# A change to a kernel

A Trainium2 kernel in raw Bass for eight cores. Each change is traced through the code before it is run; then its result is given, and at the end why.

## The inputs

From the reference program:

~~~python
kernel_name = 'mk_recurrent_d1_jaxref_1024_37c899'
~~~

The reference program's inputs, by name, type and shape, before any split over the cores:

~~~text
L0_attn_input_sequence: float32 [8, 2048, 1024]
L0_attn_steps_raw: float32 [256]
L0_attn_G_raw: float32 [256]
L0_attn_A_raw: float32 [256]
L0_attn_B_mat: float32 [256, 1024, 2]
L0_attn_C_mat: float32 [1024, 256, 2]
L0_attn_D_vec: float32 [1024]
L0_ffn_gate_w: float32 [16, 1024]
L0_ffn_gate_bias: float32 [16]
L0_ffn_gate_proj: float32 [16, 1408, 1024]
L0_ffn_up_proj: float32 [16, 1408, 1024]
L0_ffn_down_proj: float32 [16, 1024, 1408]
L0_ffn_shared_gate_w: float32 [2816, 1024]
L0_ffn_shared_up_w: float32 [2816, 1024]
L0_ffn_shared_down_w: float32 [1024, 2816]
~~~

## The kernel

This version passes the check below. Parts that the changes do not touch are left out, as marked.

~~~python
import numpy as np
import ml_dtypes
from contextlib import ExitStack
import concourse.bass as bass
import concourse.mybir as mybir
from concourse.bass_utils import run_bass_kernel_spmd
F32 = mybir.dt.float32
BF16 = mybir.dt.bfloat16
I32 = mybir.dt.int32
AF = mybir.ActivationFunctionType
ALU = mybir.AluOpType
AX = mybir.AxisListType
H = 1024
# ... lines 14 to 21 left out
IC = 11
NO = 18
K = 4
N0 = 8
NR = 47
N1 = N0 + NR
NST = N1 + 8
M0, M1, MT = 2 * N0, 2 * N1, 2 * NST
# ... lines 30 to 37 stand in the diff
FAR = 4000
CF = {}
_o = 0
for _nm, _w in (("ident", 128), ("tril", 128), ("gwT", 128), ("bias", 16),
                ("prm", 6), ("iota", NR), ("iok", 16), ("l16", 256),
# ... lines 43 to 46 left out
SMALL = ("steps", "Sv", "rS", "alpha", "m12", "m21", "m22", "ap2", "det", "beta",
         "rbeta", "n11", "n12", "n21", "n22", "sig2", "s1", "s2", "gr", "ar")
NP = 6
DL = 1
# ... lines 51 to 53 left out
WS = 8
NTI = M1 - M0
SIDE = 4
SIDE2 = 12
def build_nc():
    nc = bass.Bass("TRN2", target_bir_lowering=False)
    x_d = nc.dram_tensor("x", [L, H], F32, kind="ExternalInput")
    out_d = nc.dram_tensor("out", [L, H], F32, kind="ExternalOutput")
    bT_d = nc.dram_tensor("bT", [H, 2 * P], F32, kind="ExternalInput")
# ... lines 63 to 74 stand in the diff
    def sem(name):
        return es.enter_context(nc.semaphore(name))
# ... lines 77 to 79 left out
    def at(name, cols, dt, off):
        return nc.alloc_sbuf_tensor_at(name, [128, cols], dt, offset=off)
# ... lines 82 to 89 left out
        def put(self, name, cols, dt):
            return at(name, cols, dt, self.take(cols * size[dt]))
    R = Region(BASE, TOP)
    wset = R.put("wset", S, BF16)
# ... lines 94 to 96 left out
    xgT = [R.put(f"xgT{i}", 2 * H, BF16) for i in range(2)]
# ... lines 98 to 107 left out
    prm = {nm: R.put("p_" + nm, 2, F32) for nm in SMALL}
    zre = R.put("zre", 4, F32)
    zim = R.put("zim", 4, F32)
    q4 = [R.put(f"q4_{i}", 4, F32) for i in range(4)]
# ... lines 112 to 114 left out
    xl1 = R.put("xl1", 4, F32)
# ... lines 116 to 120 left out
    tril = cf[:, CF["tril"]:CF["tril"] + 128]
    identb = cb[:, 0:128]
    before = cb[:, 128:256]
    onesb = cb[:, 256:384]
    iotab = cb[:, 384:512]
# ... lines 126 to 132 stand in the diff
    K22 = R.put("K22", 256, F32)
    G0 = R.pos
    G = [R.put(f"G{m}", 512, F32) for m in range(4)]
    bu_in = R.put("bu_in", 512, F32)
    xts = R.put("xts", H, BF16)
    s_o = R.put("s_o", H, BF16)
# ... lines 139 to 143 left out
    wcm = at("wcm", 1024, F32, G0 + 8192 + 2048)
# ... lines 145 to 183 left out
    sg = [RF.put(f"sg{i}", H, F32) for i in range(2)]
    ysb = [ysb0] + [at(f"ysb{1 + i}", H, F32, SG0 + 4096 * (i - 1)) for i in range(3)]
# ... lines 186 to 189 left out
    ps_y = [psum(f"ps_y{i}", 512, F32) for i in range(2)]
    ps_t = psum("ps_t", 1024, BF16)
    ps_s = psum("ps_s", 512, F32)
    ps_ln = [[ps_g[0], ps_g[1]], [ps_u[0], ps_u[1]]]
# ... lines 194 to 201 stand in the diff
    s_xt = [sem(f"s_xt{i}") for i in range(4)]
    s_xg = [sem(f"s_xg{i}") for i in range(4)]
# ... lines 204 to 214 left out
    s_pv = sem("s_pv")
    s_pa = sem("s_pa")
# ... lines 217 to 226 left out
    s_score = sem("s_score")
# ... lines 228 to 237 left out
    s_wev = sem("s_wev")
    s_tr = sem("s_tr")
    s_ev = sem("s_ev")
    s_gu = sem("s_gu")
    s_sil = sem("s_sil")
    s_m = sem("s_m")
    s_d = sem("s_d")
    s_yev = sem("s_yev")
# ... lines 246 to 249 left out
    s_recv = sem("s_recv")
    s_x2f = sem("s_x2f")
    s_x2b = sem("s_x2b")
    s_yc = sem("s_yc")
# ... lines 254 to 258 left out
            return None
        return r // 2, 3 * (r % 2) + place
# ... lines 261 to 267 stand in the diff
        return s_ld[b], 16 * NSUB[b] * (min(n, N1) - N0 + 1)
    def x_landed(m):
        routed = [i for i in range(m % 4, m + 1, 4) if M0 <= i < M1]
        if M0 <= m < M1:
# ... lines 272 to 275 left out
    with nc.Block() as block:
        @block.sync
        def _(sync):
# ... lines 279 to 287 left out
            def load_x(m, tt):
                sync.wait_ge(s_xst[tt % 2], 16 * (tt // 2 + 1))
                if m >= 4:
                    sync.wait_ge(s_tr, m - 3)
                sync.dma_start(out=xt[m % 4][:, :],
                               in_=xn_d[tt * 128:(tt + 1) * 128, :]
                               ).then_inc(s_xt[m % 4], 16)
            def store_y(m):
                sync.wait_ge(s_yev, half(m, 1) + 1)
# ... lines 297 to 315 left out
            for m in range(4):
                load_x(m, m)
            for n in range(NST + DL):
# ... lines 319 to 326 stand in the diff
                        out=Dbc[:, :], in_=bass.AP(dvec_d, 0, [[0, 128], [1, H]])
                    ).then_inc(s_dld, 16)
                for t in range(2):
                    if n < N0:
# ... lines 331 to 335 left out
                ci = r // 2
                if r % 2 == 0 and 0 <= ci <= NCH + 1:
                    if 2 <= ci:
                        sync.wait_ge(s_recv, 5 * (ci - 1))
                        sync.dma_start(out=sdr_d[(ci - 2) * 128:(ci - 1) * 128, :],
                                       in_=s_o[:, :]).then_inc(s_sst, 16)
                    if ci < NCH:
# ... lines 343 to 345 left out
                        else:
                            sync.wait_ge(s_G, ci)
# ... lines 348 to 354 left out
                nd = n - DL
# ... lines 356 to 358 left out
                if n == N1:
                    sync.wait_ge(s_sst, 16 * NCH)
                    sync.wait_ge(s_wc, 1)
                    sync.wait_ge(*y_stored(M1 - 1))
# ... lines 363 to 382 left out
            sync.wait_ge(s_out[1], 128)
        @block.gpsimd
# ... lines 385 to 391 stand in the diff
                        in_=w_d[b][j][0:128, :]).then_inc(s_w0[b], 16)
            gpsimd.dma_start(
                out=B_bf.ap().rearrange("p (h c) -> p h c", h=HC),
                in_=bT_d.ap().rearrange("(h p) c -> p h c", p=128)).then_inc(s_bld, 16)
            last_row = gpsimd.to_reg(NO * 128 - 1)
            def gather(m):
                gpsimd.wait_ge(s_tr, m - 3)
                gpsimd.indirect_dma_start(
                    out=xt[m % 4][:, :], out_offset=None, in_=xn_d[:, :],
                    in_offset=bass.IndirectOffsetOnAxis(
                        ap=idx_tok[:, m - M0:m - M0 + 1], axis=0)
                ).then_inc(s_xg[m % 4], 16)
            gpsimd.wait_ge(s_idx, 1)
            gather(M0)
            gather(M0 + 1)
            def load_block(n, b):
# ... lines 408 to 414 stand in the diff
                        gpsimd.dma_start(out=dst, in_=w_d[b][j][17 * 128:, :]
                                         ).then_inc(s_ld[b], 16)
                        continue
                    gpsimd.indirect_dma_start(
                        out=dst, out_offset=None, in_=w_d[b][j][:, :],
                        in_offset=bass.IndirectOffsetOnAxis(
                            ap=ldidx[:, n - N0:n - N0 + 1], axis=0),
                        bounds_check=last_row, oob_is_err=False
                    ).then_inc(s_ld[b], 16)
            for n in range(N0, N1 + 1 + DL):
                if n <= N1:
# ... lines 426 to 431 stand in the diff
                        if m < M1:
                            gather(m)
                    load_block(n, 2)
                if n == WS + 2:
# ... lines 436 to 440 left out
            for m in range(M1 - 4, M1):
                gpsimd.wait_ge(*y_stored(m))
            for t in range(16):
                if t >= 2:
                    gpsimd.wait_ge(s_yc, half(t - 2, 1) + 1)
# ... lines 446 to 452 left out
        def _(tensor):
# ... lines 454 to 464 left out
            for tt in range(NTT):
                tensor.wait_ge(s_xn, tt + 1)
                for rnd in range(2):
                    if tt >= 2:
                        tensor.wait_ge((s_le0, s_le1)[rnd], tt - 1)
                    for q in range(4):
                        c0 = (rnd * 4 + q) * 128
# ... lines 472 to 478 left out
            def turn_x(m):
                tensor.wait_ge(*x_landed(m))
                if m > 0:
                    tensor.wait_ge(s_ev, m)
# ... lines 483 to 485 left out
                t.then_inc(s_tr, 1)
            def gate_up(n, j):
# ... lines 488 to 495 stand in the diff
                    for m, ps in ((0, ps_g), (1, ps_u)):
                        for hc in range(HC):
                            o = CO[c] + (2 * hc + m) * CW[c] + (2 * (j % 2) + q) * 128
                            ins = tensor.matmul(
                                ps[k % 2][:, q * 256:(q + 1) * 256],
                                wset[:, o:o + 128],
# ... lines 502 to 527 stand in the diff
                if k == 0:
                    tensor.wait_ge(s_G, ci + 1)
                    if ci == 0:
                        tensor.wait_ge(s_wev, 2)
                if k == 3:
                    tensor.wait_ge(s_x2b, ci + 1)
                    if ci == 0:
                        tensor.wait_ge(s_cld, 16)
                if ci > 0 or k > 0:
                    tensor.wait_ge(s_recv, 5 * ci + k)
# ... lines 538 to 547 stand in the diff
                    else:
                        c0 = ct * H + (k - 3) * 512
                        t = tensor.matmul(ps_s[:, :], x2b[:, cs],
                                          C_bf[:, c0:c0 + 512],
                                          start=(ct == 0), stop=(ct == 3))
                t.then_inc(s_rec, 1)
            def place(n, i):
                if n < N0 and i < 2:
# ... lines 556 to 582 left out
                elif n in (TS, TS + 1):
                    tensor.wait_ge(s_hot, n - TS + 1)
                    tensor.wait_ge(s_bue, 2 * n + 2)
                    for q in range(32):
                        t = tensor.matmul(
                            ps_s[:, 0:2 * NTI], rowh[:, q * 128:(q + 1) * 128],
# ... lines 589 to 591 left out
                elif n in (WS, WS + 1) and i == 2:
                    tensor.wait_ge(s_wc, 1)
# ... lines 594 to 600 stand in the diff
                    t.then_inc(s_wt, 1)
                elif rec_stage(n, i):
# ... lines 603 to 607 left out
            for n in range(NST + DL):
                if n < NST:
                    gate_up(n, 0)
# ... lines 611 to 622 stand in the diff
                    gate_up(n, 3)
                    place(n, 0)
# ... lines 625 to 627 left out
        @block.scalar
        def _(scalar):
# ... lines 630 to 641 stand in the diff
                    scalar.wait_ge(s_sq, tt - 1)
                scalar.activation(junk[tt % 2][:, :], xs[tt][:, :],
                                  AF.Square, accum_out=ssq[:, tt:tt + 1]
                                  ).then_inc(s_sq, 1)
            def deviation(g):
                scalar.wait_ge(s_var, g + 1)
                scalar.activation(rstd[:, 2 * g:2 * g + 2], ssq[:, 2 * g:2 * g + 2],
                                  AF.Sqrt, bias=eps[:, :]).then_inc(s_sd, 1)
# ... lines 650 to 652 left out
            for tt in range(NTT):
# ... lines 654 to 656 left out
                scalar.activation(xnb[tt % 2][:, :], xs[tt][:, :],
                                  AF.Copy).then_inc(s_xnb, 1)
# ... lines 659 to 662 left out
                scalar.wait_ge(s_lt, 2 * tt + 2)
                if tt >= 2:
# ... lines 665 to 670 stand in the diff
            def silu(n, j):
                k, w = pair(n, j), 512 if j < 5 else 256
                scalar.wait_ge(s_gu, k + 1)
                if k >= 2:
                    scalar.wait_ge(s_m, k - 1)
                scalar.activation(sil[k % 2][:, 0:w], ps_g[k % 2][:, 0:w],
                                  AF.Silu).then_inc(s_sil, 1)
            def out_y(m, h):
# ... lines 679 to 686 stand in the diff
                    scalar.wait_ge(s_bust, 16 * m)
                scalar.activation(bu_sb[:, :], ps_s[:, :], AF.Copy).then_inc(s_bue, 1)
            def out_gate(t):
                scalar.wait_ge(s_yc, half(t, 1) + 1)
                scalar.activation(sg[t % 2][:, :], acc[t % 2][:, :],
                                  AF.Silu).then_inc(s_fs, 1)
            def out_x2(n):
                for i in range(3):
                    st = rec_stage(n, i)
                    if st and st[1] == 2:
                        ci = st[0]
                        scalar.wait_ge(s_x2f, ci + 1)
                        if ci > 0:
                            scalar.wait_ge(s_rec, 5 * ci)
                        scalar.activation(x2b[:, 0:256], G[0][:, 0:256], AF.Copy)
                        scalar.activation(x2b[:, 256:512], G[0][:, 256:512], AF.Copy,
                                          scale=-1.0).then_inc(s_x2b, 1)
            for n in range(NST + DL):
                nd = n - DL
                if n < NST:
                    silu(n, 0)
# ... lines 708 to 717 stand in the diff
                if n < NST:
                    silu(n, 2)
                if nd >= N1:
                    out_gate(2 * (nd - N1) + 1)
                if n < NST:
                    silu(n, 3)
                    if n < N0:
# ... lines 725 to 730 left out
        def _(vector):
            n_dve = 0
            def done(ins):
                nonlocal n_dve
                n_dve += 1
                ins.then_inc(s_dve, 1)
                vector.wait_ge(s_dve, n_dve)
            p_ = {nm: prm[nm][:, :] for nm in SMALL}
            s1, s2 = p_["s1"], p_["s2"]
            vector.memset(eps[:, :], 1e-5)
            vector.memset(S1[0][:, :], 0.0)
            vector.memset(S2[0][:, :], 0.0)
# ... lines 743 to 788 stand in the diff
            def variance(g, t):
                done(t)
                cs = slice(2 * g, 2 * g + 2)
                done(vector.tensor_scalar_mul(mean[:, cs], mean[:, cs], 1.0 / H))
                done(vector.tensor_mul(rstd[:, cs], mean[:, cs], mean[:, cs]))
                vector.wait_ge(s_sq, 2 * g + 2)
                vector.scalar_tensor_tensor(ssq[:, cs], ssq[:, cs], 1.0 / H, rstd[:, cs],
                                            ALU.mult, ALU.subtract).then_inc(s_var, 1)
            def norm(tt):
                if tt % 2 == 0:
                    cs = slice(tt, tt + 2)
# ... lines 800 to 807 left out
            for tt in range(NTT):
# ... lines 809 to 815 left out
                if tt >= 2:
# ... lines 817 to 822 stand in the diff
                return t.ap().rearrange("p (a b) -> p a b", b=n)
            def v1(t):
                return t.ap().rearrange("p (a o) -> p a o", o=1)
            def bc_in(t, cols, n):
                return bass.AP(t, 0, [[cols, 128], [1, cols], [0, n]])
            def bc_c(nm, reps, n):
                return bass.AP(cf, CF[nm], [[NCF, 128], [0, reps], [1, n]])
# ... lines 830 to 843 left out
            def routing():
                vector.wait_ge(s_score, 1)
# ... lines 846 to 890 left out
            def places():
# ... lines 892 to 894 left out
                vector.tensor_copy(slot[:, :], ps_s[:, 0:256]).then_inc(s_prev, 1)
# ... lines 896 to 952 left out
            def take_tokens(g):
                vector.wait_ge(s_tok, g + 1)
                if g == 0:
                    vector.tensor_copy(toks[:, :], ps_s[:, 0:2 * NTI]).then_inc(s_toke, 1)
                    return
                vector.wait_ge(s_toke, 1)
                vector.tensor_add(toks[:, :], toks[:, :],
                                  ps_s[:, 0:2 * NTI]).then_inc(s_toke, 1)
                vector.wait_ge(s_toke, 2)
                vector.scalar_tensor_tensor(
                    idx_tok[:, :], toks[:, NTI:2 * NTI], 128.0, toks[:, 0:NTI],
                    ALU.mult, ALU.add).then_inc(s_idx, 1)
            def loads():
# ... lines 966 to 979 left out
                done(vector.tensor_scalar(row, cnt, 128.0,
                                          cf[:, CF["pcol"]:CF["pcol"] + 1],
                                          ALU.mult, ALU.add))
# ... lines 983 to 990 left out
            def pq(t, row, c0, rows, n):
# ... lines 992 to 997 stand in the diff
                done(vector.memset(pq(Pq, 0, 0, 4, 1), 1.0))
                yield
                done(vector.memset(pq(Qq, 0, 0, 4, 1), 0.0))
                yield
                zr, zi = v1(zre), v1(zim)
                done(vector.tensor_copy(pq(Pq, 0, 1, 4, 1), zr))
                yield
                done(vector.tensor_copy(pq(Qq, 0, 1, 4, 1), zi))
# ... lines 1006 to 1008 left out
                while c < 129:
# ... lines 1010 to 1020 left out
                    d1, d2 = dd(dA, n, 4), dd(dB, n, 4)
# ... lines 1022 to 1036 left out
                d1, d2 = dd(dA, 128, 2), dd(dB, 128, 2)
# ... lines 1038 to 1052 left out
                for mi in range(4):
# ... lines 1054 to 1056 left out
                    done(vector.tensor_tensor(d1, base, c2("n11" if mi < 2 else "n21", 128),
                                              ALU.mult))
                    yield
                    done(vector.tensor_tensor(d2, base, c2("n12" if mi < 2 else "n22", 128),
                                              ALU.mult))
                    yield
                    dm = d1 if mi < 2 else d2
# ... lines 1064 to 1067 left out
                    yield
                    done(vector.tensor_tensor(d1, d1, c2("m21", 128), ALU.mult))
# ... lines 1070 to 1103 stand in the diff
            def r4(t, cols, a, b, c, o=0):
                return bass.AP(t, o, [[cols, 128], [a, 2], [b, 2], [c, 128]])
            def g4(t):
                return r4(t, 512, 256, 128, 1)
            def make_G(ci):
# ... lines 1109 to 1122 stand in the diff
                if k == 5:
                    if ci + 1 < NCH:
                        make_G(ci + 1)
                    return
                a, b = S1[ci % 2], S2[ci % 2]
                an, bn = S1[1 - ci % 2], S2[1 - ci % 2]
# ... lines 1129 to 1143 stand in the diff
                elif k == 2:
                    vector.tensor_tensor(g4(G[1]), r4(Qq, 516, 0, 129, 1),
                                         g4(ps_s), ALU.mult).then_inc(s_recv, 1)
                    done(vector.tensor_tensor(g4(G[2]), r4(K21, 256, 0, 128, 1),
                                              r4(a, 4, 2, 1, 0), ALU.mult))
                    vector.wait_ge(s_recv, 5 * ci + 3)
                    done(vector.tensor_add(G[0][:, :], G[0][:, :], G[1][:, :]))
                    done(vector.tensor_tensor(g4(G[1]), r4(K22, 256, 0, 128, 1),
                                              r4(b, 4, 2, 1, 0), ALU.mult))
                    done(vector.tensor_add(G[0][:, :], G[0][:, :], G[2][:, :]))
                    vector.tensor_add(G[0][:, :], G[0][:, :],
                                      G[1][:, :]).then_inc(s_x2f, 1)
# ... lines 1156 to 1160 left out
                    vector.wait_ge(s_x2f, ci + 1)
                    done(vector.tensor_copy(
                        v1(bn), bass.AP(G[0], 127, [[512, 128], [128, 4], [1, 1]])))
                else:
                    h = k - 3
                    hs = slice(h * 512, (h + 1) * 512)
                    if h == 0:
                        vector.wait_ge(s_xtsld, 16 * (ci + 1))
                        if ci == 0:
                            vector.wait_ge(s_dld, 16)
                        else:
                            vector.wait_ge(s_sst, 16 * ci)
                    else:
                        vector.wait_ge(s_recv, 5 * ci + k)
                    done(vector.tensor_mul(G[3][:, :], xts[:, hs], Dbc[:, hs]))
                    vector.wait_ge(s_rec, 5 * ci + k + 1)
                    vector.tensor_add(s_o[:, hs], G[3][:, :],
                                      ps_s[:, :]).then_inc(s_recv, 1)
# ... lines 1179 to 1186 left out
            def add_shared(t):
                for h in range(2):
                    hs = slice(h * 512, (h + 1) * 512)
                    vector.wait_ge(s_d, half(M1 + t, h) + 1)
                    vector.tensor_add(acc[t % 2][:, hs], acc[t % 2][:, hs],
                                      ps_y[h][:, :]).then_inc(s_yc, 1)
# ... lines 1193 to 1230 left out
            def beside_down(n):
# ... lines 1232 to 1235 left out
                elif n == TS:
                    rest(later)
                    take_tokens(0)
                    some(second, SIDE2)
                elif n == TS + 1:
                    rest(second)
                    take_tokens(1)
                elif n < WS:
                    some(powers, SIDE2)
# ... lines 1245 to 1252 stand in the diff
                elif rec_stage(n, 2):
                    recur(*rec_stage(n, 2))
# ... lines 1255 to 1257 left out
            for n in range(NST + DL):
                e = 2 * (n - DL - N1)
                for j in range(NP):
                    if j == 2:
                        if n > 0:
                            beside_down(n - 1)
# ... lines 1264 to 1276 stand in the diff
                            add_shared(e + 1)
                    if n < NST:
# ... lines 1279 to 1288 left out
def kernel(L0_attn_input_sequence, L0_attn_steps_raw, L0_attn_G_raw,
# ... lines 1290 to 1305 left out
    sd = np.asarray(L0_ffn_shared_down_w, f32).reshape(H, 2, I_E).transpose(1, 0, 2)
    d_all = np.concatenate([sd[0:1], np.asarray(L0_ffn_down_proj, f32),
                            sd[1:2]]).transpose(0, 2, 1)
    ws = {}
    c0 = 0
    for b, w in enumerate(CW + (H,)):
        if b < 3:
            gu = np.stack([g_all[:, :, c0:c0 + w], u_all[:, :, c0:c0 + w]], axis=2)
# ... lines 1314 to 1323 stand in the diff
        cf[:, CF[nm]:CF[nm] + a.shape[-1]] = a
    p = np.arange(128)
    const("ident", np.eye(128))
    const("tril", np.triu(np.ones((128, 128))))
    const("gwT", gate_w.T.reshape(HC, 128, 16).transpose(1, 0, 2).reshape(128, 128))
    const("bias", np.asarray(L0_ffn_gate_bias, f32).reshape(1, 16))
    const("prm", np.concatenate(
        [np.asarray(a, f32).reshape(2, 128).T
# ... lines 1332 to 1339 left out
    cb = np.concatenate([np.eye(128), np.triu(np.ones((128, 128)), 1),
                         np.ones((128, 128)), np.tile(p[None], (128, 1))],
# ... lines 1342 to 1350 left out
~~~

## The check

Each version is built for the chip and then run in the instruction-level simulator with its race detector on. The run must end, and the outputs must be finite and agree with the reference within bounds. A version can fail by a data race, a semaphore race, a deadlock, NaN or inf, wrong values, a read of memory that it has not written, or a refusal by the build. The simulator fills memory that was never written with NaN and refuses most reads of bytes that still belong to an earlier tile.

## Change 1, to the kernel above

~~~diff
--- before.py
+++ after.py
@@ -30,8 +30,8 @@
 CW = (512, 512, 384)
 CIC = (4, 4, 3)
 CO = (0, 8192, 16384)
-WDO = 22528
-BLK = ((0, 8192), (8192, 8192), (16384, 6144), (22528, 11264))
+WDO = (22528, 28160)
+BLK = ((0, 8192), (8192, 8192), (16384, 6144), (22528, 5632), (28160, 5632))
 S = 33792
 SUB = [[(o, min(2048, n - o)) for o in range(0, n, 2048)] for _, n in BLK]
 NSUB = [len(_s) for _s in SUB]
@@ -63,12 +63,13 @@
     cT_d = nc.dram_tensor("cT", [2 * P, H], F32, kind="ExternalInput")
     dvec_d = nc.dram_tensor("dvec", [1, H], F32, kind="ExternalInput")
     w_d = [[nc.dram_tensor(f"w{b}_{j}", [NO * 128, n], F32, kind="ExternalInput")
-            for j, (_, n) in enumerate(SUB[b])] for b in range(4)]
+            for j, (_, n) in enumerate(SUB[b])] for b in range(5)]
     cf_d = nc.dram_tensor("cf", [128, NCF], F32, kind="ExternalInput")
     cb_d = nc.dram_tensor("cb", [128, 512], BF16, kind="ExternalInput")
     xn_d = nc.dram_tensor("xn", [L, H], BF16, kind="Internal")
     bu_d = nc.dram_tensor("bu", [L, 2 * P], F32, kind="Internal")
     sdr_d = nc.dram_tensor("s", [L, H], BF16, kind="Internal")
+    xT_d = nc.dram_tensor("xT", [N0 * 128, 2 * H], BF16, kind="Internal")
     y0_d = nc.dram_tensor("y0", [L, H], F32, kind="Internal")
     ys_d = nc.dram_tensor("ys", [NR * 256, H], F32, kind="Internal")
     es = ExitStack()
@@ -126,7 +127,7 @@
     U0 = R.pos
     C_bf = R.put("C_bf", 4 * H, BF16)
     Dbc = R.put("Dbc", H, F32)
-    W = R.put("W", 4 * 256, F32)
+    W = R.put("W", 3 * 256, F32)
     Pq = R.put("Pq", 4 * 129, F32)
     Qq = R.put("Qq", 4 * 129, F32)
     K21 = R.put("K21", 256, F32)
@@ -194,8 +195,10 @@
     s_cst = sem("s_cst")
     s_x = [sem(f"s_x{i}") for i in range(8)]
     s_xst = [sem(f"s_xst{i}") for i in range(2)]
-    s_w0 = [sem(f"s_w0_{b}") for b in range(4)]
-    s_ld = [sem(f"s_ld{b}") for b in range(4)]
+    s_w0 = [sem(f"s_w0_{b}") for b in range(5)]
+    s_ld = [sem(f"s_ld{b}") for b in range(5)]
+    s_xTst = [sem(f"s_xTst{i}") for i in range(2)]
+    s_xTld = [sem(f"s_xTld{i}") for i in range(2)]
     s_bld = sem("s_bld")
     s_cld = sem("s_cld")
     s_dld = sem("s_dld")
@@ -261,7 +264,7 @@
     def pair(n, j):
         return NP * n + j
     def half(m, h):
-        return 2 * m + h
+        return 2 * m + h if m >= M1 else 4 * (m // 2) + 2 * h + m % 2
     def loaded(n, b):
         if n < N0:
             return s_w0[b], 16 * NSUB[b]
@@ -319,8 +322,19 @@
                 for m in (2 * n + 4, 2 * n + 5):
                     if m < M0:
                         load_x(m, m)
-                    if M1 <= m < MT:
-                        load_x(m, m - M1)
+                if n < N0:
+                    sync.wait_ge(s_ev, 2 * n + 2)
+                    sync.dma_start(out=xT_d[n * 128:(n + 1) * 128, :],
+                                   in_=xgT[n % 2][:, :]).then_inc(s_xTst[n % 2], 16)
+                if N1 <= n + 1 < NST:
+                    i = n + 1 - N1
+                    if i == 0:
+                        sync.wait_ge(s_xTst[0], 8 * N0)
+                        sync.wait_ge(s_xTst[1], 8 * N0)
+                    sync.wait_ge(s_gu, pair(n - 1, NP - 1) + 1)
+                    sync.dma_start(out=xgT[(n + 1) % 2][:, :],
+                                   in_=xT_d[i * 128:(i + 1) * 128, :]
+                                   ).then_inc(s_xTld[(n + 1) % 2], 16)
                 if n == WS:
                     sync.wait_ge(s_gate, NTT)
                     sync.dma_start(
@@ -385,7 +399,7 @@
         def _(gpsimd):
             for g in range(8):
                 gpsimd.wait_ge(s_x[g], 32)
-            for b in range(4):
+            for b in range(5):
                 for j, (o, w) in enumerate(SUB[b]):
                     gpsimd.dma_start(
                         out=wset[:, BLK[b][0] + o:BLK[b][0] + o + w],
@@ -408,7 +422,7 @@
                 if b < 3:
                     gpsimd.wait_ge(s_gu, pair(n - 1, 2 * b + 1) + 1)
                 else:
-                    gpsimd.wait_ge(s_d, half(2 * n - 1, 1) + 1)
+                    gpsimd.wait_ge(s_d, half(2 * n - 1, b - 3) + 1)
                 for j, (o, w) in enumerate(SUB[b]):
                     dst = wset[:, BLK[b][0] + o:BLK[b][0] + o + w]
                     if n == N1:
@@ -426,6 +440,7 @@
                     load_block(n, 0)
                 if n - DL >= N0:
                     load_block(n - DL, 3)
+                    load_block(n - DL, 4)
                 if n <= N1:
                     load_block(n, 1)
                     for m in (2 * n + 2, 2 * n + 3):
@@ -488,8 +503,10 @@
                 k, c = pair(n, j), j // 2
                 if j % 2 == 0 and (n == 0 or N0 <= n <= N1):
                     tensor.wait_ge(*loaded(n, c))
-                if j == 0:
+                if j == 0 and n < N1:
                     tensor.wait_ge(s_ev, 2 * n + 2)
+                elif j == 0:
+                    tensor.wait_ge(s_xTld[n % 2], 16 * ((n - N1) // 2 + 1))
                 if k >= 2:
                     tensor.wait_ge(s_m, k - 1)
                 for q in range(2 if j < 5 else 1):
@@ -502,26 +519,26 @@
                                 xgT[n % 2][:, hc * 256:(hc + 1) * 256],
                                 start=(hc == 0), stop=(hc == HC - 1))
                 ins.then_inc(s_gu, 1)
-            def down(n, t):
-                m = 2 * n + t
+            def down(n, t, h):
+                u = half(2 * n + t, h)
                 if t == 0:
                     if n == 0 or N0 <= n <= N1:
-                        tensor.wait_ge(*loaded(n, 3))
-                    tensor.wait_ge(s_m, pair(n, NP - 1) + 1)
-                for h in range(2):
-                    if m == 0:
-                        tensor.wait_ge(s_score, 1)
-                    elif m <= M1:
-                        tensor.wait_ge(s_yev, half(m - 1, h) + 1)
-                    else:
-                        tensor.wait_ge(s_yc, half(m - 1 - M1, h) + 1)
-                    for ic in range(IC):
-                        o = WDO + ic * H + h * 512
-                        ins = tensor.matmul(
-                            ps_y[h][:, :],
-                            act[n % 2][:, ic * 256 + t * 128:ic * 256 + (t + 1) * 128],
-                            wset[:, o:o + 512], start=(ic == 0), stop=(ic == IC - 1))
-                    ins.then_inc(s_d, 1)
+                        tensor.wait_ge(*loaded(n, 3 + h))
+                    if h == 0:
+                        tensor.wait_ge(s_m, pair(n, NP - 1) + 1)
+                if u < 2:
+                    tensor.wait_ge(s_score, 1)
+                elif u - 2 < 2 * M1:
+                    tensor.wait_ge(s_yev, u - 1)
+                else:
+                    tensor.wait_ge(s_yc, u - 1 - 2 * M1)
+                for ic in range(IC):
+                    o = WDO[h] + ic * 512
+                    ins = tensor.matmul(
+                        ps_y[u % 2][:, :],
+                        act[n % 2][:, ic * 256 + t * 128:ic * 256 + (t + 1) * 128],
+                        wset[:, o:o + 512], start=(ic == 0), stop=(ic == IC - 1))
+                ins.then_inc(s_d, 1)
             def recur(ci, k):
                 if k > 4:
                     return
@@ -538,10 +555,8 @@
                 for ct in range(4):
                     cs = slice(ct * 128, (ct + 1) * 128)
                     if k == 0:
-                        for m in range(2):
-                            t = tensor.matmul(ps_s[:, m * 4 + ct:m * 4 + ct + 1],
-                                              G[m][:, cs], tril[:, 127:128],
-                                              start=True, stop=True)
+                        t = tensor.matmul(ps_s[:, ct:ct + 1], G[0][:, cs],
+                                          tril[:, 127:128], start=True, stop=True)
                     elif k < 3:
                         t = tensor.matmul(ps_s[:, cs], G[1 + k][:, cs], tril,
                                           start=True, stop=True)
@@ -594,7 +609,7 @@
                     tensor.wait_ge(s_bue, NTT)
                     if n > WS:
                         tensor.wait_ge(s_wev, 1)
-                    for q in range(4):
+                    for q in range(4 if n == WS else 2):
                         c0 = (n - WS) * 512 + q * 128
                         t = tensor.transpose(ps_s[:, q * 128:(q + 1) * 128],
                                              wcm[:, c0:c0 + 128], ident)
@@ -611,12 +626,20 @@
                     gate_up(n, 1)
                 if n >= DL:
                     place(n - 1, 2)
-                    down(n - DL, 0)
-                if n + 1 < NST:
+                    down(n - DL, 0, 0)
+                    if n - DL < N1:
+                        down(n - DL, 1, 0)
+                    else:
+                        down(n - DL, 0, 1)
+                if n + 1 < N1:
                     turn_x(2 * n + 2)
                 if n >= DL:
-                    down(n - DL, 1)
-                if n + 1 < NST:
+                    if n - DL < N1:
+                        down(n - DL, 0, 1)
+                    else:
+                        down(n - DL, 1, 0)
+                    down(n - DL, 1, 1)
+                if n + 1 < N1:
                     turn_x(2 * n + 3)
                 if n < NST:
                     gate_up(n, 2)
@@ -630,12 +653,6 @@
             scalar.wait_ge(s_cst, 32)
             scalar.activation(prm["steps"][:, :], cf[:, CF["prm"]:CF["prm"] + 2],
                               AF.Sigmoid).then_inc(s_pa, 1)
-            scalar.wait_ge(s_pv, 1)
-            scalar.activation(prm["s2"][:, :], prm["s1"][:, :], AF.Tanh,
-                              scale=1.0 / 1.99).then_inc(s_pa, 1)
-            scalar.wait_ge(s_pv, 2)
-            scalar.activation(prm["beta"][:, :], prm["s2"][:, :],
-                              AF.Sqrt).then_inc(s_pa, 1)
             def square(tt):
                 scalar.wait_ge(s_x[tt // 2], 32)
                 if tt >= 2:
@@ -665,6 +682,14 @@
                     scalar.wait_ge(s_gate, tt - 1)
                 scalar.activation(xn_f[tt % 2][:, 512:1024], ps_ln[tt % 2][1][:, :],
                                   AF.Copy).then_inc(s_le1, 1)
+                if tt == 3:
+                    scalar.wait_ge(s_pv, 1)
+                    scalar.activation(prm["s2"][:, :], prm["s1"][:, :], AF.Tanh,
+                                      scale=1.0 / 1.99).then_inc(s_pa, 1)
+                if tt == 9:
+                    scalar.wait_ge(s_pv, 2)
+                    scalar.activation(prm["beta"][:, :], prm["s2"][:, :],
+                                      AF.Sqrt).then_inc(s_pa, 1)
             scalar.wait_ge(s_gate, NTT)
             scalar.activation(score[:, :], ps_y[0][:, 0:256],
                               AF.Sigmoid).then_inc(s_score, 1)
@@ -679,8 +704,9 @@
                 scalar.wait_ge(s_d, half(m, h) + 1)
                 if h == 0 and m >= 4:
                     scalar.wait_ge(*y_stored(m - 4))
-                scalar.activation(ysb[m % 4][:, h * 512:(h + 1) * 512], ps_y[h][:, :],
-                                  AF.Copy).then_inc(s_yev, 1)
+                scalar.activation(ysb[m % 4][:, h * 512:(h + 1) * 512],
+                                  ps_y[half(m, h) % 2][:, :], AF.Copy
+                                  ).then_inc(s_yev, 1)
             def out_bu(m):
                 scalar.wait_ge(s_bu, m + 1)
                 if m >= 1:
@@ -708,10 +734,10 @@
                     silu(n, 1)
                 if 0 <= nd < N1:
                     out_y(2 * nd, 0)
-                    out_y(2 * nd, 1)
+                    out_y(2 * nd + 1, 0)
                 out_x2(n - 1)
                 if 0 <= nd < N1:
-                    out_y(2 * nd + 1, 0)
+                    out_y(2 * nd, 1)
                     out_y(2 * nd + 1, 1)
                 if nd >= N1:
                     out_gate(2 * (nd - N1))
@@ -743,46 +769,94 @@
             vector.wait_ge(s_cst, 32)
             graw = cf[:, CF["prm"] + 2:CF["prm"] + 4]
             araw = cf[:, CF["prm"] + 4:CF["prm"] + 6]
-            done(vector.tensor_scalar_max(p_["gr"], graw, 0.0))
-            done(vector.tensor_scalar_max(p_["ar"], araw, 0.0))
-            vector.wait_ge(s_pa, 1)
-            done(vector.tensor_mul(s1, p_["steps"], p_["gr"]))
-            done(vector.tensor_scalar_add(p_["Sv"], s1, 1.0))
-            done(vector.reciprocal(p_["rS"], p_["Sv"]))
-            done(vector.tensor_mul(s1, p_["steps"], p_["steps"]))
-            done(vector.tensor_mul(s1, s1, p_["ar"]))
-            vector.tensor_mul(s1, s1, p_["rS"]).then_inc(s_pv, 1)
-            vector.wait_ge(s_pa, 2)
-            done(vector.tensor_scalar_mul(p_["alpha"], s2, 1.99))
-            done(vector.reciprocal(s1, p_["steps"]))
-            done(vector.tensor_mul(s2, p_["alpha"], s1))
-            done(vector.tensor_scalar_mul(p_["m12"], s2, -1.0))
-            done(vector.tensor_mul(p_["m21"], p_["steps"], p_["rS"]))
-            done(vector.tensor_scalar(p_["m22"], p_["alpha"], -1.0, 1.0,
-                                      ALU.mult, ALU.add))
-            done(vector.tensor_add(s1, p_["rS"], p_["m22"]))
-            done(vector.tensor_scalar_mul(p_["ap2"], s1, 0.5))
-            done(vector.tensor_mul(s1, p_["rS"], p_["m22"]))
-            done(vector.tensor_mul(s2, p_["m12"], p_["m21"]))
-            done(vector.tensor_sub(p_["det"], s1, s2))
-            done(vector.tensor_mul(s1, p_["ap2"], p_["ap2"]))
-            done(vector.tensor_sub(s2, p_["det"], s1))
-            vector.tensor_scalar_max(s2, s2, 1e-20).then_inc(s_pv, 1)
-            vector.wait_ge(s_pa, 3)
-            done(vector.reciprocal(p_["rbeta"], p_["beta"]))
-            done(vector.tensor_sub(s1, p_["rS"], p_["ap2"]))
-            done(vector.tensor_mul(p_["n11"], s1, p_["rbeta"]))
-            done(vector.tensor_mul(p_["n12"], p_["m12"], p_["rbeta"]))
-            done(vector.tensor_mul(p_["n21"], p_["m21"], p_["rbeta"]))
-            done(vector.tensor_sub(s1, p_["m22"], p_["ap2"]))
-            done(vector.tensor_mul(p_["n22"], s1, p_["rbeta"]))
-            done(vector.tensor_mul(p_["sig2"], p_["steps"], p_["m21"]))
-            done(vector.reciprocal(s1, p_["det"]))
-            done(vector.tensor_copy(zre[:, 0:2], p_["ap2"]))
-            done(vector.tensor_copy(zim[:, 0:2], p_["beta"]))
-            done(vector.tensor_mul(zre[:, 2:4], p_["ap2"], s1))
-            done(vector.tensor_mul(s2, p_["beta"], s1))
-            done(vector.tensor_scalar_mul(zim[:, 2:4], s2, -1.0))
+            def steps_of(part):
+                if part == 0:
+                    done(vector.tensor_scalar_max(p_["gr"], graw, 0.0))
+                    yield
+                    done(vector.tensor_scalar_max(p_["ar"], araw, 0.0))
+                    yield
+                    vector.wait_ge(s_pa, 1)
+                    done(vector.tensor_mul(s1, p_["steps"], p_["gr"]))
+                    yield
+                    done(vector.tensor_scalar_add(p_["Sv"], s1, 1.0))
+                    yield
+                    done(vector.reciprocal(p_["rS"], p_["Sv"]))
+                    yield
+                    done(vector.tensor_mul(s1, p_["steps"], p_["steps"]))
+                    yield
+                    done(vector.tensor_mul(s1, s1, p_["ar"]))
+                    yield
+                    vector.tensor_mul(s1, s1, p_["rS"]).then_inc(s_pv, 1)
+                    yield
+                if part == 1:
+                    vector.wait_ge(s_pa, 2)
+                    done(vector.tensor_scalar_mul(p_["alpha"], s2, 1.99))
+                    yield
+                    done(vector.reciprocal(s1, p_["steps"]))
+                    yield
+                    done(vector.tensor_mul(s2, p_["alpha"], s1))
+                    yield
+                    done(vector.tensor_scalar_mul(p_["m12"], s2, -1.0))
+                    yield
+                    done(vector.tensor_mul(p_["m21"], p_["steps"], p_["rS"]))
+                    yield
+                    done(vector.tensor_scalar(p_["m22"], p_["alpha"], -1.0, 1.0,
+                                              ALU.mult, ALU.add))
+                    yield
+                    done(vector.tensor_add(s1, p_["rS"], p_["m22"]))
+                    yield
+                    done(vector.tensor_scalar_mul(p_["ap2"], s1, 0.5))
+                    yield
+                    done(vector.tensor_mul(s1, p_["rS"], p_["m22"]))
+                    yield
+                    done(vector.tensor_mul(s2, p_["m12"], p_["m21"]))
+                    yield
+                    done(vector.tensor_sub(p_["det"], s1, s2))
+                    yield
+                    done(vector.tensor_mul(s1, p_["ap2"], p_["ap2"]))
+                    yield
+                    done(vector.tensor_sub(s2, p_["det"], s1))
+                    yield
+                    vector.tensor_scalar_max(s2, s2, 1e-20).then_inc(s_pv, 1)
+                    yield
+                if part == 2:
+                    vector.wait_ge(s_pa, 3)
+                    done(vector.reciprocal(p_["rbeta"], p_["beta"]))
+                    yield
+                    done(vector.tensor_sub(s1, p_["rS"], p_["ap2"]))
+                    yield
+                    done(vector.tensor_mul(p_["n11"], s1, p_["rbeta"]))
+                    yield
+                    done(vector.tensor_mul(p_["n12"], p_["m12"], p_["rbeta"]))
+                    yield
+                    done(vector.tensor_mul(p_["n21"], p_["m21"], p_["rbeta"]))
+                    yield
+                    done(vector.tensor_sub(s1, p_["m22"], p_["ap2"]))
+                    yield
+                    done(vector.tensor_mul(p_["n22"], s1, p_["rbeta"]))
+                    yield
+                    done(vector.tensor_mul(p_["sig2"], p_["steps"], p_["m21"]))
+                    yield
+                    done(vector.reciprocal(s1, p_["det"]))
+                    yield
+                    done(vector.tensor_copy(zre[:, 0:2], p_["ap2"]))
+                    yield
+                    done(vector.tensor_copy(zim[:, 0:2], p_["beta"]))
+                    yield
+                    done(vector.tensor_mul(zre[:, 2:4], p_["ap2"], s1))
+                    yield
+                    done(vector.tensor_mul(s2, p_["beta"], s1))
+                    yield
+                    done(vector.tensor_scalar_mul(zim[:, 2:4], s2, -1.0))
+                    yield
+            def some(gen, n):
+                for _ in range(n):
+                    if next(gen, 0) == 0:
+                        return
+            def rest(gen):
+                for _ in gen:
+                    pass
+            prm_0, prm_1, prm_2 = steps_of(0), steps_of(1), steps_of(2)
             def add_up(tt):
                 vector.wait_ge(s_x[tt // 2], 32)
                 return vector.reduce_sum(mean[:, tt:tt + 1], xs[tt][:, :], axis=AX.X)
@@ -817,6 +891,12 @@
                     vector.wait_ge(s_gate, tt - 1)
                 vector.tensor_copy(xn_f[tt % 2][:, 0:512],
                                    ps_ln[tt % 2][0][:, :]).then_inc(s_le0, 1)
+                if tt in (0, 1):
+                    some(prm_0, 4)
+                elif 5 <= tt < 9:
+                    some(prm_1, 4)
+                elif 11 <= tt < 14:
+                    some(prm_2, 5)
                 if tt % 2 == 1 and tt + 1 < NTT:
                     norm(tt + 1)
             def v3(t, n):
@@ -992,6 +1072,10 @@
                 return bass.AP(t, row * 129 + c0, [[516, 128], [129, rows], [1, n]])
             def dd(t, n, rows):
                 return bass.AP(t, 0, [[516, 128], [n, rows], [1, n]])
+            def w_cols(i):
+                return wcm[:, i * 256:(i + 1) * 256].rearrange("p (a b) -> p a b", b=128)
+            def end_c(t):
+                return bass.AP(t, 127, [[516, 128], [129, 2], [0, 128]])
             def c2(nm, n):
                 return bass.AP(prm[nm], 0, [[2, 128], [1, 2], [0, n]])
             def tables():
@@ -1070,34 +1154,34 @@
                     yield
                     done(vector.tensor_tensor(d2, d2, c2("sig2", 128), ALU.mult))
                     yield
-                    t = vector.tensor_add(
-                        wcm[:, mi * 256:(mi + 1) * 256].rearrange(
-                            "p (a b) -> p a b", b=128), d1, d2)
+                    t = vector.tensor_add(w_cols(mi if mi < 2 else mi - 1), d1, d2)
                     if mi < 3:
                         done(t)
                     yield
+                    if mi == 1:
+                        done(vector.tensor_tensor(d1, w_cols(0), end_c(Pq), ALU.mult))
+                        yield
+                        done(vector.tensor_tensor(d2, w_cols(1), end_c(Qq), ALU.mult))
+                        yield
+                        done(vector.tensor_add(w_cols(0), d1, d2))
+                        yield
                 t.then_inc(s_wc, 1)
             def places_first():
                 yield from places()
                 yield from loads()
                 yield from tokens(0)
-            def some(gen, n):
-                for _ in range(n):
-                    if next(gen, 0) == 0:
-                        return
-            def rest(gen):
-                for _ in gen:
-                    pass
             def times_up(n, j):
                 k, w = pair(n, j), 512 if j < 5 else 256
                 vector.wait_ge(s_sil, k + 1)
-                if n >= 2 and j == 0:
+                if j == 0 and n >= 2:
                     vector.wait_ge(s_d, half(2 * n - 3, 1) + 1)
                 vector.tensor_mul(act[n % 2][:, j * 512:j * 512 + w],
                                   sil[k % 2][:, 0:w], ps_u[k % 2][:, 0:w]
                                   ).then_inc(s_m, 1)
             def out_x(m):
                 vector.wait_ge(s_tr, m + 1)
+                if 4 <= m < M0 + 4 and m % 2 == 0:
+                    vector.wait_ge(s_xTst[m // 2 % 2], 16 * (m // 4))
                 vector.tensor_copy(
                     bass.AP(xgT[m // 2 % 2], (m % 2) * 128, [[2 * H, 128], [256, HC], [1, 128]]),
                     ps_t.ap().rearrange("p (h c) -> p h c", h=HC)).then_inc(s_ev, 1)
@@ -1109,14 +1193,12 @@
                 vector.wait_ge(s_buld, 16 * (ci + 1))
                 if ci > 0:
                     vector.wait_ge(s_recv, 5 * ci)
-                for m in range(4):
+                for i, m in enumerate((0, 2, 3)):
                     t = vector.tensor_tensor(
                         G[m].ap().rearrange("p (a b) -> p a b", a=2),
-                        bass.AP(W, m * 256, [[1024, 128], [0, 2], [1, 256]]),
+                        bass.AP(W, i * 256, [[768, 128], [0, 2], [1, 256]]),
                         bu_in.ap().rearrange("p (a b) -> p a b", a=2), ALU.mult)
                 t.then_inc(s_G, 1)
-            def col4(t, o):
-                return bass.AP(t, o, [[516, 128], [0, 2], [129, 2]])
             def two(t):
                 return bass.AP(t, 0, [[2, 128], [0, 2], [1, 2]])
             def recur(ci, k):
@@ -1129,15 +1211,7 @@
                 if k < 3:
                     vector.wait_ge(s_rec, 5 * ci + k + 1)
                 if k == 0:
-                    done(vector.tensor_tensor(
-                        v3(xl1, 2), col4(Pq, 127),
-                        ps_s[:, 0:4].rearrange("p (a b) -> p a b", b=2), ALU.mult))
-                    t = vector.tensor_tensor(
-                        v3(q4[0], 2), col4(Qq, 127),
-                        ps_s[:, 4:8].rearrange("p (a b) -> p a b", b=2), ALU.mult)
-                    t.then_inc(s_recv, 1)
-                    vector.wait_ge(s_recv, 5 * ci + 1)
-                    done(vector.tensor_add(xl1[:, :], xl1[:, :], q4[0][:, :]))
+                    vector.tensor_copy(xl1[:, :], ps_s[:, 0:4]).then_inc(s_recv, 1)
                 elif k == 1:
                     vector.tensor_tensor(g4(G[0]), r4(Pq, 516, 0, 129, 1),
                                          g4(ps_s), ALU.mult).then_inc(s_recv, 1)
@@ -1245,8 +1319,9 @@
                 elif n in (WS, WS + 1):
                     vector.wait_ge(s_wt, n - WS + 1)
                     c0 = (n - WS) * 512
-                    vector.tensor_copy(W[:, c0:c0 + 512],
-                                       ps_s[:, :]).then_inc(s_wev, 1)
+                    w = min(512, 768 - c0)
+                    vector.tensor_copy(W[:, c0:c0 + w],
+                                       ps_s[:, 0:w]).then_inc(s_wev, 1)
                 elif n == CH0 - 1:
                     vector.wait_ge(s_wev, 2)
                     make_G(0)
@@ -1264,13 +1339,13 @@
                         if e >= 0:
                             add_pair(e, 3)
                             add_shared(e)
-                        if n + 1 < NST:
+                        if n + 1 < N1:
                             out_x(2 * n + 2)
                         if e >= 0:
                             add_pair(e + 1, 0)
                             add_pair(e + 1, 1)
                             add_pair(e + 1, 2)
-                        if n + 1 < NST:
+                        if n + 1 < N1:
                             out_x(2 * n + 3)
                         if e >= 0:
                             add_pair(e + 1, 3)
@@ -1314,10 +1389,12 @@
             blk = gu.reshape(NO, HC, 128, 2, w).transpose(0, 2, 1, 3, 4)
             c0 += w
         else:
-            blk = d_all.reshape(NO, IC, 128, H).transpose(0, 2, 1, 3)
-        blk = blk.reshape(NO * 128, BLK[b][1])
-        for j, (off, n) in enumerate(SUB[b]):
-            ws[f"w{b}_{j}"] = np.ascontiguousarray(blk[:, off:off + n])
+            blk = d_all.reshape(NO, IC, 128, 2, 512).transpose(0, 2, 3, 1, 4)
+        blk = blk.reshape(NO * 128, -1)
+        for i in ((b,) if b < 3 else (3, 4)):
+            for j, (off, n) in enumerate(SUB[i]):
+                off += (i - b) * BLK[3][1]
+                ws[f"w{i}_{j}"] = np.ascontiguousarray(blk[:, off:off + n])
     cf = np.zeros((128, NCF), f32)
     def const(nm, a):
         a = np.asarray(a, f32)
~~~

### Trace

1. The hunks in diff order.
   - `WDO`/`BLK` split the down block into two halves of 5632 columns. `w_d`, `s_w0`, `s_ld` grow to five, and `xT_d`, `s_xTst`, `s_xTld` are new.
   - `W` shrinks to 768 columns.
   - `half` is renumbered for m < M1.
   - Sync stores `xgT` to DRAM for n < 8 and reloads it for n >= 55.
   - Gpsimd loads blocks 3 and 4 separately.
   - `gate_up`, `down` and the tensor loop follow, with `ps_y[u % 2]`.
   - Recurrence stage k = 0 uses one matmul per chunk, and fewer `W` transposes run.
   - Scalar moves Tanh and Sqrt into the norm loop and reorders `out_y`.
   - Vector turns the parameter chain into generators, folds the table, adds an `out_x` wait and shortens `make_G`.
   - The host repacks the down weights.

2. Weights. 11 × 512 = 5632, and 22528 + 5632 = 28160, with the end at 33792 = `S`. `SUB` gives pieces of 2048, 2048, 1536, so `NSUB` is 3. The host transpose `(0, 2, 3, 1, 4)` lays each row out as half, ic, 512. `off += (i - b) * BLK[3][1]` picks the second half at 5632. `o = WDO[h] + ic * 512` reads the same order.

3. `half`. For n < 55 the tensor order is (t0,h0), (t1,h0), (t0,h1), (t1,h1), and 4n + 2h + t gives 4n, 4n+1, 4n+2, 4n+3. For m = 110 the value is 220, which continues after 219. From there the order is (0,0), (0,1), (1,0), (1,1), matching 2m + h. Scalar issues `out_y` in the same order, so `s_yev` counts the same numbering.

4. Can `down` overwrite an unread bank? u writes `ps_y[u % 2]`; its last user is u−2, whose evacuation brings `s_yev` to u−1, exactly the wait. At u = 220 and 221 the waits are 219 and 220. At u = 222 it becomes `s_yc` >= 1, the count of u = 220. u = 0 and 1 wait for `s_score`. In the tail u % 2 equals h, as `add_shared` reads `ps_y[h]`. No bank is shared early.

5. Weight reload. `load_block(n, 3)` waits `half(2n-1, 0) + 1` = 4(n−1)+2, after both h0 products of n−1. Block 4 waits 4n. `down` waits `loaded(n, 3 + h)` at t = 0 for either h, before the t = 1 product of that half. `act` reuse waits `half(2n-3, 1) + 1` = 4(n−2)+4, the last product of n−2, in both ranges.

6. `half(t, 1)` is also used with `s_yc` and a relative t, in `out_gate` and gpsimd. There t < 110, so the numbering changed: t = 0 gives 3 where the counter needs 2, t = 1 gives 4, t = 2 gives 7, t = 14 gives 31, t = 15 gives 32. Even t waits for one increment too many, so a hang is possible if `add_shared(t+1)` h = 0 needs what waits behind it.
   - At scalar n = 56, `out_gate(0)` follows `silu(n, 0)` and `silu(n, 1)`.
   - Vector runs `add_shared(0)`, `add_pair(1, ...)`, `add_shared(1)` at j = 2, with `times_up` 0 and 1 before it.
   - The tensor's u = 222 waits `s_yc` >= 1.
   - Gpsimd's t = 1 work has no such wait, and t = 3 waits 4.
   
   No printed edge leads back, and 32 increments reach every threshold. It is an over-wait. The body of `add_pair` is left out.

7. The DRAM detour. At n < 8 sync waits `s_ev` 2n+2 and stores `xgT[n % 2]`. Vector overwrites that slot for n+2: m = 4 waits 16 on slot 0, m = 6 waits 16 on slot 1, m = 18 waits 64 on slot 1 (stores 1, 3, 5, 7). Odd m follows on the same engine. The reload starts at n = 54 after both counters reach 64, four stores each. It waits `s_gu` for `gate_up(53, 5)`, the last reader of slot 1. `gate_up(55)` waits `s_xTld[1]` >= 16, 56 waits slot 0 at 16, 57 waits slot 1 at 32. Row i is n+1−55, so tiles 0 to 7 return, as `load_x(m, m - M1)` gave.

8. Does this stall sync in a cycle? The store for n needs `s_ev` from iteration n−1, and `out_x(2n+4)` needs it only in iteration n+1. The reload for n+1 needs the tensor's iteration n−1. At n = 55 sync waits for y of nd = 54, made in scalar iteration 55 without the reload of 57. `turn_x` and `out_x` both stop at n+1 < 55, so `s_tr` and `s_ev` agree at 110.

9. Reordered scalar. `out_x2` now sits before `out_y(2nd, 1)`. It waits on vector's `beside_down(n-1)`, fed by `place(n-1, 2)`, which the tensor issues before the downs. Of scalar's `out_y`, `down(nd, 0, 1)` needs only `out_y(2nd, 0)`, already done. This does not close a ring.

10. Parameter chain. Part 0 has 8 instructions and 2 × 4 steps; part 1 has 14 and 16; part 2 has 14 and 15. `next(gen, 0)` returns None while running, so `some` does not stop early. `s_pv` 1 comes in vector tt = 1 and is needed at scalar tt = 3; `s_pa` 2 is needed at vector tt = 5; `s_pv` 2 comes at tt = 8 and is needed at scalar tt = 9; `s_pa` 3 is needed at tt = 11. Rewrites of `s1` and `s2` follow those waits, and the other links use `done`, which supplies a same-engine semaphore wait, one of the cures that the Trainium skill names for a stale read after a write on VectorE.

11. Recurrence fold. Previously the end value was P[127]·ΣW0·bu + Q[127]·ΣW1·bu. Now `w_cols(0)` becomes W0·P127 + W1·Q127 per state and half, before the transpose; `end_c` reads offsets 127 and 129+127, as `col4` did. Table 2 then goes to `w_cols(1)` after its reader is done, and table 3 to `w_cols(2)`. Transposes fill 512 and 256 columns. `make_G` maps G0, G2, G3 to W slots 0, 1, 2 with row step 768. Stages k = 1, 2 read G2, G3; G1 is written in k = 2 before its read.

12. `xl1` is copied without `done`. No printed line of k = 1 reads it, and k = 2 waits `s_recv` 5ci+3 before its later part, which covers the copy. The tensor's k = 1 waits `s_recv` 5ci+1 before rewriting `ps_s`.

13. Three extra yields enter the table generator. The lines that finish `powers` are not all printed, so whether `s_wc` arrives in time rests on unseen lines. `wcm` fills the 4096 bytes of `xts` and `s_o`, and its offset from `G0` shifts with them. `W` loses 1024 bytes, so space is no issue.

14. No fault closes on the printed lines. The riskiest new access is the reload of `xgT` over the last gate-up reads, closed by `sync.wait_ge(s_gu, pair(n - 1, NP - 1) + 1)` and the `s_xTld` wait. What remains is a possible hang through the stretched `s_yc` waits or the longer table generator, both touching unprinted code. The forecast is a pass.

Verdict before the run: it passes the check (chance of passing: 80 in 100).

### Result

The version passed the check. It also gave the right result on a Trainium2 chip.

## Why change 1 passed

A near version failed with a semaphore race:

~~~text
SemaphoreRace: SP (I-641) increments semaphore 122:s_xTld from 16 to 32 and is not ordered after PE (I-17350)'s wait for it >= 16, which can be met by SP (I-635) (incremented it to 16) and also by this update: on hardware the wait may pass after either.
~~~

From that version to this one:

~~~diff
--- before.py
+++ after.py
@@ -198,6 +198,6 @@
     s_w0 = [sem(f"s_w0_{b}") for b in range(5)]
     s_ld = [sem(f"s_ld{b}") for b in range(5)]
-    s_xTst = sem("s_xTst")
-    s_xTld = sem("s_xTld")
+    s_xTst = [sem(f"s_xTst{i}") for i in range(2)]
+    s_xTld = [sem(f"s_xTld{i}") for i in range(2)]
     s_bld = sem("s_bld")
     s_cld = sem("s_cld")
@@ -326,13 +326,14 @@
                     sync.wait_ge(s_ev, 2 * n + 2)
                     sync.dma_start(out=xT_d[n * 128:(n + 1) * 128, :],
-                                   in_=xgT[n % 2][:, :]).then_inc(s_xTst, 16)
+                                   in_=xgT[n % 2][:, :]).then_inc(s_xTst[n % 2], 16)
                 if N1 <= n + 1 < NST:
                     i = n + 1 - N1
                     if i == 0:
-                        sync.wait_ge(s_xTst, 16 * N0)
+                        sync.wait_ge(s_xTst[0], 8 * N0)
+                        sync.wait_ge(s_xTst[1], 8 * N0)
                     sync.wait_ge(s_gu, pair(n - 1, NP - 1) + 1)
                     sync.dma_start(out=xgT[(n + 1) % 2][:, :],
                                    in_=xT_d[i * 128:(i + 1) * 128, :]
-                                   ).then_inc(s_xTld, 16)
+                                   ).then_inc(s_xTld[(n + 1) % 2], 16)
                 if n == WS:
                     sync.wait_ge(s_gate, NTT)
@@ -506,5 +507,5 @@
                     tensor.wait_ge(s_ev, 2 * n + 2)
                 elif j == 0:
-                    tensor.wait_ge(s_xTld, 16 * (n - N1 + 1))
+                    tensor.wait_ge(s_xTld[n % 2], 16 * ((n - N1) // 2 + 1))
                 if k >= 2:
                     tensor.wait_ge(s_m, k - 1)
@@ -1181,5 +1182,5 @@
                 vector.wait_ge(s_tr, m + 1)
                 if 4 <= m < M0 + 4 and m % 2 == 0:
-                    vector.wait_ge(s_xTst, 16 * (m // 2 - 1))
+                    vector.wait_ge(s_xTst[m // 2 % 2], 16 * (m // 4))
                 vector.tensor_copy(
                     bass.AP(xgT[m // 2 % 2], (m % 2) * 128, [[2 * H, 128], [256, HC], [1, 128]]),
~~~

The riskiest point is two `xgT` reloads in flight at once. At n = 55 sync issues the load of tile 56 after `s_gu` reaches `pair(54, 5) + 1`. That does not order it after the PE's wait for tile 55.

In the near version both loads raised one `s_xTld`, and `gate_up(55)` waited for 16. The message says this: the increment from 16 to 32 by SP (I-641) is not ordered after the PE (I-17350) wait for >= 16, which I-635 also meets. By the counts these are the loads of tiles 56 and 55, the second and the first DMA to raise `s_xTld`.

Here `s_xTld[(n + 1) % 2]` separates them. The next increment on slot 1 is the load of tile 57. It waits for `pair(55, 5) + 1`, an increment of `s_gu` that the PE makes after its own wait for 16. Slot 0 repeats this with tiles 56 and 58.

`s_xTst` follows the same pattern: `out_x(4)` waits for 16 on slot 0, and store 2 needs `s_ev` at 6, after that wait. The message names only `s_xTld`.

The deciding rule comes from the message and from the Trainium skill's DMA page: two DMAs in flight on one semaphore can fill each other's count, so where a wait counts only one of them, each slot in flight needs its own.

The trace in hindsight. The forecast was right. Step 7 decided it: it counted the per-slot stores and loads (16, 16, 32; 64 on each store semaphore) and named the `s_gu` wait. It used that wait to protect the last reads of `xgT`. It never asked whether a later load could raise `s_xTld[1]` with no order after the PE's wait for 16 or after the load which that wait counts, which is the risk the near version shows.

The result settles step 6's doubt over the stretched `s_yc` waits (3 for 2, 31 for 30) and step 13's over the longer table generator: no hang. Steps 6, 12 and 13 rested partly on left-out lines: `add_pair`, the readers of `xl1`, the end of `powers`.

To carry over. When a change adds DMA loads or stores into alternating buffers, check for each wait that the next DMA on the same semaphore is issued only after that wait has passed or after the increments that it counts have arrived; guarding the buffer's last reader does not show this unless the guard also follows the wait or those increments.
